# First chunk's convolution taps moved from the tensor engine to the vector engine, with tap semaphore counts and the prologue's projection order reworked

A Trainium2 kernel in raw Bass, reviewed for correctness before it was run.

## The reference

~~~python
import numpy as np
import jax
import jax.numpy as jnp
def _softmax(x, axis=-1):
    return jax.nn.softmax(x, axis=axis)
def _gelu(x):
    return jax.nn.gelu(x, approximate=True)
def _silu(x):
    return jax.nn.silu(x)
def _sigmoid(x):
    return jax.nn.sigmoid(x)
def _layernorm(x, axis=-1, eps=1e-05):
    m = jnp.mean(x, axis=axis, keepdims=True)
    v = jnp.var(x, axis=axis, keepdims=True)
    return (x - m) / jnp.sqrt(v + eps)
def _scatter_add(tgt, idx, src, axis=0):
    return tgt.at[idx].add(src)
def _segment_sum(src, seg, n):
    return jax.ops.segment_sum(src, seg, n)
kernel_name = 'mk_adaln_d1_jaxref_r4_1663d6'
def setup_inputs(seed: int=0):
    np.random.seed(seed)
    _w = jnp.asarray
    def _L0_attn_setup():
        import jax, jax.numpy as jnp
        import numpy as np
        B, L, H = (1, 512, 512)
        E, N, K, R = (1024, 16, 4, 128)
        def _mamba_mixer(hidden_states, in_proj_w, conv_w, conv_b, x_proj_w, dt_proj_w, dt_proj_b, A_log, D, out_proj_w):
            proj = jnp.einsum('blh,eh->ble', hidden_states, in_proj_w)
            h, gate = jnp.split(proj, 2, axis=-1)
            h_c = h.transpose(0, 2, 1)
            h_c = jax.lax.conv_general_dilated(h_c, conv_w, window_strides=(1,), padding=[(K - 1, 0)], feature_group_count=E, dimension_numbers=('NCH', 'OIH', 'NCH'))
            h_c = h_c + conv_b[None, :, None]
            h = jax.nn.silu(h_c).transpose(0, 2, 1)
            ssm = jnp.einsum('ble,pe->blp', h, x_proj_w)
            dt, Bp, Cp = jnp.split(ssm, [R, R + N], axis=-1)
            dt = jax.nn.softplus(jnp.einsum('blr,er->ble', dt, dt_proj_w) + dt_proj_b)
            A = -jnp.exp(A_log)
            dA = jnp.exp(dt[..., None] * A)
            dBu = (dt * h)[..., None] * Bp[:, :, None, :]
            def step(s, xs):
                dA_t, dBu_t = xs
                s = s * dA_t + dBu_t
                return (s, s)
            s0 = jnp.zeros((h.shape[0], E, N), h.dtype)
            _, states = jax.lax.scan(step, s0, (dA.transpose(1, 0, 2, 3), dBu.transpose(1, 0, 2, 3)))
            y = jnp.einsum('lben,bln->ble', states, Cp)
            y = y + h * D
            y = y * jax.nn.silu(gate)
            return jnp.einsum('ble,he->blh', y, out_proj_w)
        key = jax.random.key(seed)
        ks = jax.random.split(key, 8)
        s = 0.02
        inp = {'hidden_states': jax.random.normal(ks[0], (B, L, H), jnp.float32), 'in_proj_w': jax.random.normal(ks[1], (2 * E, H), jnp.float32) * s, 'conv_w': jax.random.normal(ks[2], (E, 1, K), jnp.float32) * s, 'conv_b': jax.random.normal(ks[3], (E,), jnp.float32) * s, 'x_proj_w': jax.random.normal(ks[4], (R + 2 * N, E), jnp.float32) * s, 'dt_proj_w': jax.random.normal(ks[5], (E, R), jnp.float32) * s, 'dt_proj_b': jax.random.normal(ks[6], (E,), jnp.float32) * s, 'A_log': jnp.broadcast_to(jnp.log(jnp.arange(1, N + 1, dtype=jnp.float32))[None, :], (E, N)).copy(), 'D': jnp.ones((E,), jnp.float32), 'out_proj_w': jax.random.normal(ks[7], (H, E), jnp.float32) * s}
        return inp
    _L0_attn_in = _L0_attn_setup()
    def _L0_ffn_setup():
        import math
        import jax, jax.numpy as jnp
        import numpy as np
        DIM = 512
        RANK = 8
        B, T = (4, 1024)
        def _orthogonal(key, n):
            a = jax.random.normal(key, (n, n), dtype=jnp.float32)
            q, r = jnp.linalg.qr(a)
            q = q * jnp.sign(jnp.diagonal(r))[None, :]
            return q
        key = jax.random.key(seed)
        kx, kf = jax.random.split(key)
        x = jax.random.normal(kx, (B, T, DIM), dtype=jnp.float32)
        fkeys = jax.random.split(kf, RANK)
        factors = jnp.stack([_orthogonal(fkeys[r], DIM) * (r + 1) ** (-0.5) for r in range(RANK)])
        bias = jnp.zeros((DIM,), dtype=jnp.float32)
        return {'x': x, 'factors': factors, 'bias': bias}
    _L0_ffn_in = _L0_ffn_setup()
    _L0_c = _w((lambda *s: np.random.randn(*s).astype(np.float32) * 0.05)(2, 512))
    _L0_wmod = _w((lambda *s: np.random.randn(*s).astype(np.float32) * 0.05)(512, 6 * 512) * 512 ** (-0.5))
    _d = {'L0_attn_hidden_states': _L0_attn_in['hidden_states'], 'L0_attn_in_proj_w': _L0_attn_in['in_proj_w'], 'L0_attn_conv_w': _L0_attn_in['conv_w'], 'L0_attn_conv_b': _L0_attn_in['conv_b'], 'L0_attn_x_proj_w': _L0_attn_in['x_proj_w'], 'L0_attn_dt_proj_w': _L0_attn_in['dt_proj_w'], 'L0_attn_dt_proj_b': _L0_attn_in['dt_proj_b'], 'L0_attn_A_log': _L0_attn_in['A_log'], 'L0_attn_D': _L0_attn_in['D'], 'L0_attn_out_proj_w': _L0_attn_in['out_proj_w'], 'L0_ffn_factors': _L0_ffn_in['factors'], 'L0_ffn_bias': _L0_ffn_in['bias'], 'L0_c': _L0_c, 'L0_wmod': _L0_wmod}
    _x0 = _d['L0_attn_hidden_states']
    _d['L0_attn_hidden_states'] = jax.random.normal(jax.random.fold_in(jax.random.key(seed), 1), (2, 2048, 512), dtype=_x0.dtype)
    del _x0
    return _d
def reference(L0_attn_hidden_states, L0_attn_in_proj_w, L0_attn_conv_w, L0_attn_conv_b, L0_attn_x_proj_w, L0_attn_dt_proj_w, L0_attn_dt_proj_b, L0_attn_A_log, L0_attn_D, L0_attn_out_proj_w, L0_ffn_factors, L0_ffn_bias, L0_c, L0_wmod):
    def _L0_attn_ref(hidden_states, in_proj_w, conv_w, conv_b, x_proj_w, dt_proj_w, dt_proj_b, A_log, D, out_proj_w):
        import jax, jax.numpy as jnp
        import numpy as np
        B, L, H = (1, 512, 512)
        E, N, K, R = (1024, 16, 4, 128)
        def _mamba_mixer(hidden_states, in_proj_w, conv_w, conv_b, x_proj_w, dt_proj_w, dt_proj_b, A_log, D, out_proj_w):
            proj = jnp.einsum('blh,eh->ble', hidden_states, in_proj_w)
            h, gate = jnp.split(proj, 2, axis=-1)
            h_c = h.transpose(0, 2, 1)
            h_c = jax.lax.conv_general_dilated(h_c, conv_w, window_strides=(1,), padding=[(K - 1, 0)], feature_group_count=E, dimension_numbers=('NCH', 'OIH', 'NCH'))
            h_c = h_c + conv_b[None, :, None]
            h = jax.nn.silu(h_c).transpose(0, 2, 1)
            ssm = jnp.einsum('ble,pe->blp', h, x_proj_w)
            dt, Bp, Cp = jnp.split(ssm, [R, R + N], axis=-1)
            dt = jax.nn.softplus(jnp.einsum('blr,er->ble', dt, dt_proj_w) + dt_proj_b)
            A = -jnp.exp(A_log)
            dA = jnp.exp(dt[..., None] * A)
            dBu = (dt * h)[..., None] * Bp[:, :, None, :]
            def step(s, xs):
                dA_t, dBu_t = xs
                s = s * dA_t + dBu_t
                return (s, s)
            s0 = jnp.zeros((h.shape[0], E, N), h.dtype)
            _, states = jax.lax.scan(step, s0, (dA.transpose(1, 0, 2, 3), dBu.transpose(1, 0, 2, 3)))
            y = jnp.einsum('lben,bln->ble', states, Cp)
            y = y + h * D
            y = y * jax.nn.silu(gate)
            return jnp.einsum('ble,he->blh', y, out_proj_w)
        return _mamba_mixer(hidden_states, in_proj_w, conv_w, conv_b, x_proj_w, dt_proj_w, dt_proj_b, A_log, D, out_proj_w)
    def _L0_ffn_ref(x, factors, bias):
        import math
        import jax, jax.numpy as jnp
        import numpy as np
        DIM = 512
        RANK = 8
        B, T = (4, 1024)
        def _orthogonal(key, n):
            a = jax.random.normal(key, (n, n), dtype=jnp.float32)
            q, r = jnp.linalg.qr(a)
            q = q * jnp.sign(jnp.diagonal(r))[None, :]
            return q
        rank = factors.shape[0]
        mixed = jnp.einsum('btd,rde->bte', x, factors)
        mixed = mixed / math.sqrt(rank) + bias
        return mixed
    x = L0_attn_hidden_states
    mod = (_silu(L0_c) @ L0_wmod).reshape(L0_c.shape[0], 6, 1, -1)
    sa, ca, ga, sb, cb, gb = (mod[:, 0], mod[:, 1], mod[:, 2], mod[:, 3], mod[:, 4], mod[:, 5])
    ga = (2 * (ga >= 0) - 1) * jnp.maximum(jnp.abs(ga), 0.25)
    gb = (2 * (gb >= 0) - 1) * jnp.maximum(jnp.abs(gb), 0.25)
    h = _layernorm(x, axis=-1) * (1 + ca) + sa
    x = x + ga * _L0_attn_ref(h, L0_attn_in_proj_w, L0_attn_conv_w, L0_attn_conv_b, L0_attn_x_proj_w, L0_attn_dt_proj_w, L0_attn_dt_proj_b, L0_attn_A_log, L0_attn_D, L0_attn_out_proj_w)
    h = _layernorm(x, axis=-1) * (1 + cb) + sb
    x = x + gb * _L0_ffn_ref(h, L0_ffn_factors, L0_ffn_bias)
    return x
_drawn_inputs = setup_inputs
def setup_inputs(seed=0):
    import zlib
    import numpy as np
    out = dict(_drawn_inputs(seed))
    spreads = {'L0_attn_D': (1.0, 0.2), 'L0_ffn_bias': (0.0, 0.1)}
    factors = {}
    for name, (base, spread) in spreads.items():
        noise = np.random.default_rng([zlib.crc32(name.encode()), seed]).standard_normal(out[name].shape)
        drawn = base * np.exp(spread * noise) if base else spread * noise
        out[name] = jnp.asarray(drawn.astype(out[name].dtype))
    for name, factor in factors.items():
        out[name] = (out[name] * factor).astype(out[name].dtype)
    return out
~~~

## The kernel before

This version passed the check below.

Parts that the change does not touch are left out, as marked.

~~~python
from contextlib import ExitStack
import itertools
import math
import concourse.bass as bass
from concourse import mybir
F32 = mybir.dt.float32
ALU = mybir.AluOpType
ACT = mybir.ActivationFunctionType
P = 128
BATCH, SEQ, DIM = 2, 2048, 512
E, N, TAPS, RANK_DT = 1024, 16, 4, 128
RANK = 8
EPS = 1e-5
ROWS = 256
LB = ROWS // P
CHUNKS = BATCH * SEQ // ROWS
KD = DIM // P
KE = E // P
PAIRS = KE // 2
UNITS = N * PAIRS
STEPS = UNITS // 2
BANKS = 3
QUAD = 4
QUADS = UNITS // QUAD
UB_RING = 3
D_RING = 3
DVE_TAPS = 1
PE_TAPS = range(DVE_TAPS, TAPS - 1)
TAP_STEPS = 2 * DVE_TAPS
H_RING = 3
H_LATE = 3
M_AT = (2, 1)
IN_AT = ((2, 3, 4, 5, 7, 8, 9, 10), (2, 3, 4, 5, 8, 9, 10, 11))
TAP_AT = ({5: 0, 7: 1, 10: 2, 12: 3}, {5: 0, 7: 1, 11: 2, 13: 3})
ADD_AT = ({6: 0, 8: 1, 11: 2, 13: 3}, {6: 0, 8: 1, 12: 2, 14: 3})
SILU_AT = ({7: 0, 9: 1, 12: 2, 14: 3}, {8: 0, 10: 1, 14: 2, 16: 3})
P_RING = 8
U_PAIRS = 3
H_TILES, Z_TILES = 3, 3
DT_PAIRS = 5
EVERY_POOL = (2, 2, 2, 1) * PAIRS
FIRST_POOL = (2, 2, 1, 1, 2, 1, 1, 1, 1, 1, 1, 1, 1, 1, 1, 1)
FOLD_POOL = (2, 2, 1, 1, 1, 1, 2, 1, 2, 2, 2, 1, 2, 2, 1, 1)
PER = CHUNKS // BATCH
POOLED = FIRST_POOL + FOLD_POOL + EVERY_POOL * (CHUNKS - 2)
FINAL = CHUNKS - 1
CONV_B, DT_B, SKIP, A_AT = TAPS, TAPS + 1, TAPS + 2, TAPS + 3
CHAN = A_AT + N
SA, CA, SB, CB = range(4)
STAGED = [0, 1, 3, 4, 2, 5]
HALVES = 2
MODS = 6
A_JOBS, A_FREES, C_JOBS = (6, 6), 4, 7
NORMS = 2 + LB
SEAM_COLUMNS, SEAM_ADDS = PAIRS + 1, PAIRS
def wait(eng, sem, value):
    if value > 0:
        eng.wait_ge(sem, value)
def parts(unit):
    return unit // N, unit % N
def quad_of(unit):
    return unit // QUAD, unit % QUAD
def closes_pair(quad):
    return quad % (N // QUAD) == N // QUAD - 1
def on_pool(quad):
    return range(POOLED[quad]) if closes_pair(quad) else range(QUAD - POOLED[quad], QUAD)
def on_dve(unit):
    quad, i = quad_of(unit)
    return i not in on_pool(quad)
def ends_pool(unit):
    quad, i = quad_of(unit)
    return i == on_pool(quad)[-1]
def freed_at(unit):
    if not on_dve(unit):
        return unit
    return (unit | 1) + (0.6 if unit % 2 else 0.5)
def count(flags):
    return list(itertools.accumulate(int(flag) for flag in flags))
ALL_UNITS = range(UNITS * CHUNKS)
DVE_COUNT = count(on_dve(u) for u in ALL_UNITS)
FREED = sorted(ALL_UNITS, key=freed_at)
CARRIED_COUNT = dict(zip(FREED, count(on_dve(u) or ends_pool(u) for u in FREED)))
def seam_count(c):
    return c - c // PER
def seamed_count(quad):
    c, g = quad // QUADS, quad % QUADS
    return QUADS * (seam_count(c) - 1) + g + 1
def products_after(unit):
    return DVE_COUNT[unit]
def carries_after(unit):
    return CARRIED_COUNT[unit]
def bank_table():
    banks = []
    for unit in ALL_UNITS:
        banks.append(unit if unit < BANKS else banks[FREED[unit - BANKS]])
    return banks
def slot_table():
    slots, slot = [], 0
    for k in POOLED:
# ... lines 100 to 102 left out
        slot += k
    return slots
FIRST_SLOT = slot_table()
def slots_of(quad):
    return range(FIRST_SLOT[quad], FIRST_SLOT[quad] + POOLED[quad])
def turned_before(quad):
    before = quad - 1
    while before >= 0 and set(slots_of(quad)).isdisjoint(slots_of(before)):
        before -= 1
    return before + 1
def build(nc, x, win_m, xp_t, dt_t, wo_t, chan, cond_t, wmod, factors, bias, out):
    x_rows = x.rearrange("b (n t p) d -> b n p t d", t=LB, p=P)
# ... lines 115 to 120 left out
    ffn_dram = nc.dram_tensor("ffn_scratch", (HALVES, P, 2 * DIM), F32).ap()
    wo_dram = nc.dram_tensor("wo_scratch", (PAIRS, P, 2 * DIM), F32).ap()
    bc_dram = nc.dram_tensor("bc_scratch", (2, 2, N * ROWS), F32).ap()
    with ExitStack() as ctx:
        def sb(name, shape):
            return ctx.enter_context(nc.sbuf_tensor(name, shape, F32))
        def bank(name):
            return ctx.enter_context(nc.psum_tensor(name, [P, 512], F32))
        def sem(name):
            return ctx.enter_context(nc.semaphore(name))
# ... lines 131 to 137 left out
        ch = sb("ch", [P, KE, CHAN])
        conv = sb("conv", [P, KE, TAPS + 1])
        tap_diag = sb("tap_diag", [P, len(PE_TAPS), KE, P])
        decay_rate = sb("decay_rate", [P, KE, N])
# ... lines 142 to 148 left out
        hT = [sb(f"hT{i}", [P, KD, ROWS]) for i in range(H_RING)]
        pre_z = sb("pre_z", [P, 2 * 2 * (TAPS - 1 + ROWS)])
        pre = [pre_z[:, i * 2 * (TAPS - 1 + ROWS):(i + 1) * 2 * (TAPS - 1 + ROWS)].rearrange("p (j r) -> p j r", j=2)
               for i in range(2)]
        hist = [sb(f"hist{i}", [P, KE, TAPS - 1]) for i in range(BATCH)]
        tanh_s = sb("tanh_s", [P, 512])
        hc = sb("hc", [P, KE, ROWS])
# ... lines 156 to 201 left out
        xa_loaded, bn_a, stats_a, norm_a, z_a = sem("xa_loaded"), sem("bn_a"), sem("stats_a"), sem("norm_a"), sem("z_a")
        pre_made, tap_done, tapped, diag_made, tanh_h_made, skip_made = sem("pre_made"), sem("tap_done"), sem("tapped"), sem("diag_made"), sem("tanh_h_made"), sem("skip_made")
        pair_read = sem("pair_read")
        dt_made, u_made = sem("dt_made"), sem("u_made")
# ... lines 206 to 232 left out
        def wait_u(eng, pairs):
            if pairs == 1:
                eng.wait_ge(u_first, 1)
            else:
                wait(eng, u_made, pairs - 1)
        def rounds(one_round):
            for c in range(CHUNKS):
                one_round(c, c % 2, (c + 1) // 2 if c + 1 < CHUNKS else None, (c - 1) // 2 if c else None)
        @block.sync
        def _(sp):
# ... lines 243 to 249 left out
            def load_b(c, par, h):
                if c:
                    sp.wait_ge(ub_made, QUADS * c - 2 * (1 - h) - 1)
                    wait(sp, column_made, SEAM_COLUMNS * seam_count(c - 1))
                sp.wait_ge(bc_stored, 16 * c + 16)
                n0 = h * N // 2
                src = bc_dram[par, 0:1, n0 * ROWS:(n0 + N // 2) * ROWS].to_broadcast([P, N * ROWS // 2])
                sp.dma_start(b_all[:, n0:n0 + N // 2, :].rearrange("p n r -> p (n r)"), src).then_inc(b_loaded[h], 16)
            def load_c(c, par, h):
                if c:
                    sp.wait_ge(multiplied, products_after(UNITS * c - (1 if h else N // 2 + 1)))
                    sp.wait_ge(pooled, QUADS * c - 2 * (1 - h))
                sp.wait_ge(bc_stored, 16 * c + 16)
# ... lines 263 to 328 left out
            def load_xc(c):
                if c == 0:
                    sp.wait_ge(ffn_scaled, HALVES)
                wait(sp, out_stored, 16 * c)
                sp.dma_start(xc[:, :, :], rows_of(x_rows, c)).then_inc(xc_loaded, 16)
            def load_xa(c):
# ... lines 335 to 403 left out
        def _(pool):
# ... lines 405 to 416 left out
            def deviations(c, mv, nrm, done, normed, used):
                pool.wait_ge(done, c + 1)
                wait(pool, used, c)
                pool.tensor_tensor(nrm[:, 0, :], mv[:, :, 1], small[:, 1, :], ALU.add).then_inc(normed, 1)
                pool.wait_ge(normed, NORMS * c + 1)
# ... lines 422 to 442 left out
            def make_ub(quad):
# ... lines 444 to 449 left out
                if q == 0 and n % (N // 2) == 0 or quad == 1:
                    pool.wait_ge(b_loaded[2 * n // N], 16 * c + 16)
                wait(pool, scanned, QUAD * (quad - UB_RING + 1))
                pool.tensor_tensor(ub[:, slot, :, :, :],
                                   u[:, (PAIRS * c + q) % U_PAIRS, :, :].unsqueeze(1).to_broadcast([P, QUAD, 2, ROWS]),
# ... lines 455 to 470 left out
            def add_factor(r):
                pool.wait_ge(ffn_loaded, 16)
                wait(pool, fac_added, 16 * (r - 1))
                pool.dma_start(ffn[:, :, :], fac_v[r], accum_op=ALU.add).then_inc(fac_added, 16)
            def keep_wo(i):
                if i == 0:
                    pool.wait_ge(wo_loaded, 16)
                    pool.wait_ge(rows_made, BATCH)
                wait(pool, wo_stored, 16 * i)
                pool.tensor_tensor(spare[2], wo[:, 2 * i:2 * i + 2, :], ga[:, 1:2, :].to_broadcast([P, 2, DIM]),
                                   ALU.mult).then_inc(wo_kept, 1)
# ... lines 482 to 485 left out
            def keep_ffn(i):
                if i == 0:
                    pool.wait_ge(fac_added, 16 * (RANK - 1))
                    pool.wait_ge(rows_made, 2 * BATCH)
                    pool.wait_ge(c_full[1], 2)
                wait(pool, ffn_stored, 16 * i)
                pool.tensor_tensor(spare[0], ffn[:, 2 * i:2 * i + 2, :], gb[:, 1:2, :].to_broadcast([P, 2, DIM]),
                                   ALU.mult).then_inc(ffn_kept, 1)
# ... lines 494 to 556 left out
        def _(act):
            def keep_carry(unit):
# ... lines 559 to 561 left out
                if on_dve(unit):
                    act.wait_ge(multiplied, products_after(unit))
                    src = decay[bank_of[unit]][:, :].rearrange("p (j r) -> p j r", j=2)[:, :, ROWS - 1]
                    dst = kept[:, n, 2 * q:2 * q + 2]
                else:
                    act.wait_ge(scanned, unit + 1)
                    if not ends_pool(unit):
                        return
                    src = state_p[:, FIRST_SLOT[quad]:FIRST_SLOT[quad] + k, :, ROWS - 1]
                    dst = kept[:, n + 1 - k:n + 1, 2 * q:2 * q + 2]
# ... lines 572 to 594 left out
            def modulate(src, dst, j, b, shift, scale):
                for i in range(2):
                    k = 2 * j + i
                    last = act.activation(dst[:, k, :], src[:, i * ROWS:(i + 1) * ROWS], ACT.Identity,
                                          bias=mods[:, shift, k, b:b + 1], scale=mods[:, scale, k, b:b + 1])
                return last
            def z_before(c):
                normalize(c, nrm_a, xa, xa, norm_a, z_a)
            def modulate_before(c, j):
                act.wait_ge(a_full[j], A_JOBS[j] * c + 1)
                if c >= H_RING:
                    act.wait_ge(c_full[0], C_JOBS * (c - H_RING + 1))
                    act.wait_ge(c_full[1], C_JOBS * (c - H_RING + 1))
                modulate(bank_a[j], hT[c % H_RING], j, c // PER, SA, CA).then_inc(a_free[j], 1)
            def copy_h(c, q):
                i, bk = q % 2, h_lane(c, q)
                h = bk[:, :].rearrange("p (j r) -> p j r", j=2)
                pair = slice(2 * q, 2 * q + 2)
                act.wait_ge(a_full[i], A_JOBS[i] * c + 2 + q // 2)
                if c >= 3:
                    act.wait_ge(c_full[0], C_JOBS * (c - 3) + 6)
                    act.wait_ge(c_full[1], C_JOBS * (c - 3) + 6)
                wait(act, tapped, PAIRS * c + q - 1)
                step = 3 * (PAIRS * c + q)
                act.activation(pre[i][:, :, 0:TAPS - 1], hist[c // PER][:, pair, :], ACT.Copy).then_inc(h_copied, 1)
                act.activation(pre[i][:, :, TAPS - 1:], h, ACT.Copy).then_inc(h_copied, 1)
                act.wait_ge(h_copied, step + 1)
                act.activation(hist[c // PER][:, pair, :], h[:, :, ROWS - TAPS + 1:], ACT.Copy).then_inc(h_copied, 1)
                act.wait_ge(h_copied, step + 3)
                for j in range(2):
                    e = 2 * q + j
                    last = act.activation(h[:, j, :], h[:, j, :], ACT.Identity,
                                          bias=conv[:, e, TAPS:TAPS + 1], scale=conv[:, e, TAPS - 1:TAPS])
                last.then_inc(pre_made, 1)
            def tanh_before(c, q):
                act.wait_ge(tapped, PAIRS * c + q + 1)
                if q == 0 and (c >= 2):
                    act.wait_ge(c_free[1], C_JOBS * (c - 2) + 2)
                if q:
                    act.wait_ge(a_free[(q - 1) % 2], A_FREES * c + 2 + (q - 1) // 2)
                act.activation(tanh_s[:, :], h_lane(c, q)[:, :], ACT.Tanh).then_inc(tanh_h_made, 1)
            def skip(c, q):
                pair = PAIRS * c + q
                act.wait_ge(a_free[q % 2], A_FREES * c + 2 + q // 2)
                wait(act, skip_turned, pair - 1)
                for j in range(2):
                    e = 2 * q + j
                    last = act.activation(skipped[:, q % 2, j, :], hc[:, e, :], ACT.Identity, scale=ch[:, e, SKIP:SKIP + 1])
                last.then_inc(skip_made, 1)
            def copy_y(pair):
                c, q = pair // PAIRS, pair % PAIRS
                act.wait_ge(turned_p, N // QUAD * (pair + 1))
                act.wait_ge(turned_d, products_after(N * (pair + 1) - 1))
                if pair == 0:
                    act.wait_ge(stage_used[0], len(STAGED) // 2)
                if c:
                    act.wait_ge(c_full[q % 2], C_JOBS * (c - 1) + 3 + q // 2)
                elif q == 2:
                    act.wait_ge(wo_scaled, PAIRS)
                act.activation(y_rows[:, :, 2 * q * P:2 * (q + 1) * P], y_bank[:, :].rearrange("p (t e) -> p t e", t=LB),
# ... lines 655 to 658 left out
            def copy_bc(c):
                act.wait_ge(a_full[1], A_JOBS[1] * c + 4)
                wait(act, bc_stored, 16 * c)
                act.activation(bc_s[:, :], bank_a[1][0:2 * N, 0:ROWS], ACT.Copy).then_inc(a_free[1], 1)
            def soft_dt(c, q):
# ... lines 664 to 667 left out
                wait_u(act, pair - DT_PAIRS + 1)
                wait(act, decay_made, N * (pair - DT_PAIRS + 1))
                for j in range(2):
                    e, src = 2 * q + j, bank_a[q % 2][:, j * ROWS:(j + 1) * ROWS]
                    last = act.activation(dt[:, pair % DT_PAIRS, j, :], src, ACT.Softplus, bias=ch[:, e, DT_B:DT_B + 1])
                last.then_inc(dt_made, 1)
            def add_seam(quad):
                c, g = quad // QUADS, quad % QUADS
                q, n = QUAD * g // N, QUAD * g % N
                act.wait_ge(ub_made, quad)
                act.wait_ge(seam_added, SEAM_ADDS * (seam_count(c) - 1) + (min(q, 2) + 1 if q or n >= N // 2 else 0) + 1)
                act.activation(ub[:, quad % UB_RING, :, 1, 0], seam[c % 2][:, n:n + QUAD, q], ACT.Copy).then_inc(ub_seamed, 1)
            def make_column(c, q, ns=slice(0, N)):
                pair = PAIRS * c + q
                act.wait_ge(u_made, pair)
                if q == 0:
                    act.wait_ge(b_loaded[2 * ns.start // N], 16 * c + 16)
                wait(act, seam_added, SEAM_ADDS * (seam_count(c) - 1))
                act.activation(column[:, ns, q], b_all[:, ns, 0], ACT.Identity,
                               scale=u[:, pair % U_PAIRS, 1, 0:1]).then_inc(column_made, 1)
            def seam_decays(c, par, half):
                act.wait_ge(dt_made, PAIRS * c + 2 * half + 2)
                wait(act, ub_seamed, QUADS * seam_count(c - 2))
                for q in (2 * half, 2 * half + 1):
                    e, slot = 2 * q + 1, (PAIRS * c + q) % DT_PAIRS
                    last = act.activation(seam[par][:, :, q], decay_rate[:, e, :], ACT.Exp, scale=dt[:, slot, 1, 0:1])
                last.then_inc(seam_decay, 1)
            def tanh_gate(c, q):
                act.wait_ge(c_full[q % 2], C_JOBS * c + q // 2 + 1)
                if q == 0:
                    act.wait_ge(bc_stored, 16 * (c + 2))
                    act.wait_ge(a_full[0], A_JOBS[0] * (c + 2))
                    act.wait_ge(a_full[1], A_JOBS[1] * (c + 2))
                if q:
                    act.wait_ge(c_free[(q - 1) % 2], C_JOBS * c + (q - 1) // 2 + 1)
                act.activation(tanh_s[:, :], bank_c[q % 2][:, :], ACT.Tanh, scale=0.5).then_inc(tanh_g_made, 1)
            def tanh_gate_last(q):
                act.wait_ge(a_full[q % 2], a_jobs + q // 2 + 1)
                if q == 0:
                    act.wait_ge(bc_stored, 16 * CHUNKS)
                    act.wait_ge(a_full[1], a_jobs)
                    act.wait_ge(c_free[1], C_JOBS * (FINAL - 1) + 2)
                else:
                    act.wait_ge(a_free[(q - 1) % 2], a_frees + (q - 1) // 2 + 1)
                act.activation(tanh_s[:, :], bank_a[q % 2][:, :], ACT.Tanh, scale=0.5).then_inc(tanh_g_made, 1)
            def z_after(c):
                if c + 2 < CHUNKS:
                    act.wait_ge(tapped, PAIRS * (c + 3))
                normalize(c, nrm_c, xc, z2, norm_c, z_c)
            def modulate_after(c, j):
                act.wait_ge(c_full[j], C_JOBS * c + 6)
                if j == 0:
                    act.wait_ge(c_full[1], C_JOBS * c + 2)
                if c == 0:
                    act.wait_ge(ffn_stored, 16 * HALVES)
                modulate(bank_c[j], hT[c % H_RING], j, c // PER, SB, CB).then_inc(c_free[j], 1)
            def rows_absolute(i, factor):
                for b in range(BATCH):
                    act.wait_ge(rows_sign, BATCH * i + b + 1)
                    act.activation(bank_c[b][:, :], bank_c[b][:, :], ACT.Abs, scale=2.0 * factor).then_inc(rows_abs, 1)
            act.wait_ge(small_loaded, 32)
            act.activation(decay_rate[:, :, :], ch[:, :, A_AT:], ACT.Exp).then_inc(rate_exp, 1)
            act.activation(cond_s[:, :, :], cond[:, :, :], ACT.Tanh, scale=0.5).then_inc(cond_tanh, 1)
            z_before(0)
            act.wait_ge(consts_made, 2)
            act.wait_ge(mods_made, 2)
            modulate_before(0, 0)
            modulate_before(0, 1)
            copy_h(0, 0)
# ... lines 737 to 746 left out
            def one_round(c, par, la, lc):
                for s in range(STEPS):
                    a = s - H_LATE if c == 0 else s
                    step = STEPS * c + s
                    pair = 2 * step // N
# ... lines 752 to 830 left out
        def _(pe):
            def turn_skip(pair):
                pe.wait_ge(skip_made, pair + 1)
                wait(pe, y_copied, pair)
                for j in range(2):
                    for t in range(LB):
# ... lines 837 to 840 left out
            def turn_state(tile, last_of_pair):
                for j in range(2):
                    for t in range(LB):
                        at = (2 * t + j) * P
                        last = pe.matmul(y_bank[:, at:at + P], tile[:, j, t * P:(t + 1) * P], ident[:, :],
                                         start=False, stop=last_of_pair, is_transpose=True, skip_group_check=True)
                return last
            def turn_on_dve(unit):
                if on_dve(unit):
# ... lines 850 to 865 left out
            def turn_states(step):
                quad = step // 2
                first = quad % (N // QUAD) == 0
                if step % 2 and first:
                    turn_skip(quad // (N // QUAD))
                    turn_on_dve(2 * step - 2)
                if step % 2 or not first:
                    if step:
                        turn_on_dve(2 * step - 1)
                    turn_on_dve(2 * step)
            def turn_x(c, j):
                pe.wait_ge(z_a, c + 1)
                wait(pe, a_free[j], A_FREES * c)
                wait(pe, dt_made, PAIRS * c)
                for i in range(2):
                    for t in range(LB):
                        k = 2 * j + i
                        last = pe.transpose(bank_a[j][:, i * ROWS + t * P:i * ROWS + (t + 1) * P],
                                            xa[:, t, k * P:(k + 1) * P], ident[:, :])
                last.then_inc(a_full[j], 1)
            def project_in(dst, tile, hTc, j):
                for k in range(KD):
                    last = pe.matmul(dst[:, j * ROWS:(j + 1) * ROWS], tile[:, k, :], hTc[:, k, :],
                                     start=(k == 0), stop=(k == KD - 1))
                return last
            def add_tap(c, q):
                if c == 0 and q == 0:
                    pe.wait_ge(diag_made, len(PE_TAPS))
                pe.wait_ge(tap_done, TAP_STEPS * (PAIRS * c + q + 1))
                for j in range(2):
                    for i, k in enumerate(PE_TAPS):
                        last = pe.matmul(h_lane(c, q)[:, j * ROWS:(j + 1) * ROWS], tap_diag[:, i, 2 * q + j, :],
                                         pre[q % 2][:, j, k:k + ROWS], start=False, stop=(k == TAPS - 2),
                                         skip_group_check=True)
                last.then_inc(tapped, 1)
            def project_h(c, q, j):
                if j == 0 and c == 0 and q >= 2:
                    pe.wait_ge(mods_made, 2)
                elif j == 0:
                    pe.wait_ge(a_free[q % 2], A_FREES * c + 1 + q // 2)
                    if q == 0:
                        pe.wait_ge(a_free[1], A_FREES * c + 1)
                i = KE * c + 2 * q + j
                pe.wait_ge(h_loaded[i % H_TILES], 16 * (i // H_TILES + 1))
                for k in range(KD):
                    last = pe.matmul(h_lane(c, q)[:, j * ROWS:(j + 1) * ROWS], win_h[i % H_TILES][:, k, :], hT[c % H_RING][:, k, :],
                                     start=(k == 0 and j == 0), stop=(k == KD - 1), skip_group_check=True)
                last.then_inc(a_full[q % 2] if j else h_used, 1)
            def project_dt(c, q):
                if c == 0:
                    pe.wait_ge(a_free[q % 2], A_FREES * c + 2 + q // 2)
                elif q == 0:
                    pe.wait_ge(a_free[0], A_FREES * c + 3)
                    pe.wait_ge(a_free[1], A_FREES * c + 2)
                elif q == PAIRS - 1:
                    pe.wait_ge(a_free[1], A_FREES * c + 3)
                for k in (2 * q, 2 * q + 1):
                    last = pe.matmul(bank_a[0][:, 0:ROWS], xp[:, k, 0:RANK_DT], hc[:, k, :], start=(k == 0), stop=(k == KE - 1))
                if q == PAIRS - 1:
                    last.then_inc(a_full[0], 1)
            def project_b_c(c, q):
                if c == 0 and q >= 2:
                    pe.wait_ge(a_free[q % 2], A_FREES * c + 2 + q // 2)
# ... lines 929 to 942 left out
            def project_gate(c, q, j):
                if j == 0:
                    wait(pe, c_free[q % 2], C_JOBS * c + q // 2)
                i = KE * c + 2 * q + j
                pe.wait_ge(z_loaded[i % Z_TILES], 16 * (i // Z_TILES + 1))
                last = project_in(bank_c[q % 2], win_z[i % Z_TILES], hT[c % H_RING], j)
                last.then_inc(c_full[q % 2] if j else z_used, 1)
            def turn_sums(c, q):
                pe.wait_ge(y_copied, PAIRS * c + q + 1)
# ... lines 952 to 998 left out
            def project_gate_last(q, j):
                if j == 0 and q < 2:
                    pe.wait_ge(a_free[q], a_frees)
                    pe.wait_ge(dt_made, PAIRS * CHUNKS)
                elif j == 0:
                    pe.wait_ge(a_free[q % 2], a_frees + 1)
                i = KE * FINAL + 2 * q + j
                pe.wait_ge(z_loaded[i % Z_TILES], 16 * (i // Z_TILES + 1))
                made = project_in(bank_a[q % 2], win_z[i % Z_TILES], hT[FINAL % H_RING], j)
                made.then_inc(a_full[q % 2] if j else z_used, 1)
            def turn_sums_last(q):
                pe.wait_ge(y_copied, PAIRS * FINAL + q + 1)
# ... lines 1011 to 1017 left out
            def project_out_last(t, q):
# ... lines 1019 to 1021 left out
                for k in (2 * q, 2 * q + 1):
                    made = pe.matmul(bank_c[t][:, :], yg[:, k, t * P:(t + 1) * P], wo[:, k, :],
                                     start=(k == 0), stop=(k == KE - 1))
                made.then_inc(c_full[t] if q == PAIRS - 1 else sums_out, 1)
            def turn_z_last(t):
                pe.wait_ge(z_l, t + 1)
# ... lines 1028 to 1054 left out
            def mod_rows(j, b):
                pe.wait_ge(stage_loaded[j % 2], 16 * (j // 2 + 1))
                if j == 4:
                    pe.wait_ge(prep, 4)
                    pe.wait_ge(mods_made, b + 3)
                else:
                    pe.wait_ge(rows_made, b + 1)
                for k in range(KD):
                    last = pe.matmul(bank_c[b][:, :], cond_all[:, k, b, :], staged[j % 2][:, k, :],
                                     start=(k == 0), stop=(k == KD - 1))
                if b == BATCH - 1:
                    last.then_inc(stage_used[j % 2], 1)
            pe.wait_ge(prep, 2)
            row_mods(0)
            pe.wait_ge(consts_made, 2)
            turn_x(0, 0)
            turn_x(0, 1)
            row_mods(1)
            turn_mods(0)
            turn_mods(1)
            for q in range(PAIRS):
                project_h(0, q, 0)
                project_h(0, q, 1)
                if q:
                    add_tap(0, q - 1)
            pe.wait_ge(xp_loaded, 32)
            project_dt(0, 0)
            add_tap(0, PAIRS - 1)
            project_dt(0, 1)
            project_b_c(0, 0)
            project_b_c(0, 1)
            for q in range(2, PAIRS):
                project_b_c(0, q)
                project_dt(0, q)
            spread_b(0)
            expand_dt(0, 0)
            expand_dt(0, 1)
            spread_b(1)
            expand_dt(0, 2)
            expand_dt(0, 3)
            row_mods(2)
            row_mods(3)
            def one_round(c, par, la, lc):
                for s in range(STEPS):
                    a = s - H_LATE if c == 0 else s
                    if la is not None and a in ADD_AT[c > 0]:
                        add_tap(c + 1, ADD_AT[c > 0][a])
                    turn_closing(STEPS * c + s)
                    if lc is not None and s == 1:
                        project_gate(c - 1, 2, 1)
                    if lc is not None and s == 25:
                        ffn_bias(c - 1, 1)
                        project_ffn(c - 1, 1, (0,))
                    if la is not None and c and s == 9:
                        project_h(c + 1, 2, 1)
                    if la is not None and s == 17:
                        project_dt(c + 1, 1)
                    turn_states(STEPS * c + s)
                    if c == 0:
# ... lines 1114 to 1121 left out
                    if la is not None:
                        if c == 0 and s == 3:
                            turn_x(1, 0)
                            turn_x(1, 1)
                        if a in IN_AT[c > 0] and (c == 0 or s != 9):
                            i = IN_AT[c > 0].index(a)
                            project_h(c + 1, i // 2, i % 2)
                        if s in (16, 18, 19):
                            project_dt(c + 1, s - 16)
                        if s in (18, 19):
                            project_b_c(c + 1, s - 18)
                        if s == 20:
                            project_b_c(c + 1, 2)
                            project_b_c(c + 1, 3)
                        if s in (22, 23, 26, 27):
                            expand_dt(c + 1, s - 22 - 2 * (s // 26))
# ... lines 1138 to 1164 left out
                    if la is not None:
                        if 28 <= s <= 31:
                            project_gate(c, (s - 28) // 2, s % 2)
                    else:
                        if s in (17, 18, 20, 22):
                            q = {17: 0, 18: 1, 20: 2, 22: 3}[s]
# ... lines 1171 to 1201 left out
        def _(dve):
            def scan(unit):
# ... lines 1204 to 1208 left out
                if unit < QUAD:
                    dve.wait_ge(ub_first, unit + 1)
                elif i == 0 and quad // QUADS % PER:
                    dve.wait_ge(ub_seamed, seamed_count(quad))
                elif i == 0:
                    dve.wait_ge(ub_made, quad)
                if on_dve(unit):
                    dst = bk[:, :]
                else:
                    if i == on_pool(quad)[0]:
                        wait(dve, turned_p, turned_before(quad))
                    dst = state_p[:, FIRST_SLOT[quad] + i - on_pool(quad)[0], :, :].rearrange("p j r -> p (j r)")
                dve.tensor_tensor_scan(dst, bk[:, :],
                                       ub[:, quad % UB_RING, i, :, :].rearrange("p j r -> p (j r)"),
                                       carried_in[:, n, 2 * q:2 * q + 1], ALU.mult, ALU.add).then_inc(scanned, 1)
            def multiply_c(unit):
                if not on_dve(unit):
                    return
                n, i, bk = unit % N, products_after(unit) - 1, decay[bank_of[unit]]
                if unit < QUAD:
                    dve.wait_ge(c_first, 16)
                elif unit % UNITS < N:
                    dve.wait_ge(c_loaded[2 * n // N], 16 * (unit // UNITS) + 16)
                wait(dve, turned_d, i - D_RING + 1)
                dve.wait_ge(scanned, unit + 1)
                dve.tensor_tensor(sc_d[:, i % D_RING, :, :], bk[:, :].rearrange("p (j r) -> p j r", j=2),
                                  c_all[:, n:n + 1, :].to_broadcast([P, 2, ROWS]), ALU.mult).then_inc(multiplied, 1)
            def stats(c, src, stat, bn, used):
                wait(dve, used, c)
                for t in range(LB):
                    last = dve.bn_stats(stat[:, t, :], src[:, t, :])
                last.then_inc(bn, 1)
            def means(c, stat, mv, bn, done, normed):
                dve.wait_ge(bn, c + 1)
                wait(dve, normed, NORMS * c)
                for t in range(LB):
                    last = dve.bn_aggr(mv[:, t, :], stat[:, t, :])
                last.then_inc(done, 1)
            def shifts(c, mv, nrm, normed):
                dve.wait_ge(normed, NORMS * c + 2)
                for t in range(LB):
                    dve.tensor_scalar(nrm[:, 1, t:t + 1], mv[:, t, 0:1], nrm[:, 0, t:t + 1], -1.0,
                                      ALU.mult, ALU.mult).then_inc(normed, 1)
            def stats_before(c):
                dve.wait_ge(xa_loaded, 16 * c + 16)
                stats(c, xa, stat_a, bn_a, stats_a)
            def taps(c, q):
                bk = h_lane(c, q)
                dve.wait_ge(pre_made, PAIRS * c + q + 1)
                for k in range(DVE_TAPS):
                    for j in range(2):
                        e, part = 2 * q + j, bk[:, j * ROWS:(j + 1) * ROWS]
                        if k:
                            dve.wait_ge(tap_done, TAP_STEPS * (PAIRS * c + q) + 2 * (k - 1) + j + 1)
                        dve.scalar_tensor_tensor(out=part, in0=pre[q % 2][:, j, k:k + ROWS], scalar=conv[:, e, k:k + 1],
                                                 in1=part, op0=ALU.mult, op1=ALU.add).then_inc(tap_done, 1)
            def silu_before(c, q):
                dve.wait_ge(tanh_h_made, PAIRS * c + q + 1)
                wait(dve, skip_made, PAIRS * (c - 1) + q + 1)
                wait_u(dve, PAIRS * (c - 1) + q + 1)
                dve.scalar_tensor_tensor(out=hc[:, 2 * q:2 * q + 2, :].rearrange("p k r -> p (k r)"), in0=tanh_s[:, :],
                                         scalar=1.0, in1=h_lane(c, q)[:, :], op0=ALU.add,
                                         op1=ALU.mult).then_inc(a_free[q % 2], 1)
            def silu_gate(c, q):
                if q == 0 and c:
                    dve.wait_ge(c_full[1], C_JOBS * (c - 1) + 5)
                dve.wait_ge(tanh_g_made, PAIRS * c + q + 1)
                dve.scalar_tensor_tensor(out=yg[:, 2 * q:2 * q + 2, :].rearrange("p k r -> p (k r)"), in0=tanh_s[:, :],
                                         scalar=1.0, in1=bank_c[q % 2][:, :], op0=ALU.add,
                                         op1=ALU.mult).then_inc(c_free[q % 2], 1)
            def silu_gate_last(q):
                if q == 0:
                    dve.wait_ge(c_full[1], C_JOBS * (FINAL - 1) + 5)
                dve.wait_ge(tanh_g_made, PAIRS * FINAL + q + 1)
                dve.scalar_tensor_tensor(out=yg[:, 2 * q:2 * q + 2, :].rearrange("p k r -> p (k r)"), in0=tanh_s[:, :],
# ... lines 1284 to 1310 left out
            def copy_mods(i, kind):
                dve.wait_ge(mods_turned, i + 1)
                dst = mods[:, kind, :, :].rearrange("p k b -> p (k b)")
                one = 1.0 if kind in (CA, CB) else 0.0
                dve.tensor_scalar(dst, bank_c[i % 2][:, 0:KD * BATCH], one, None, ALU.add).then_inc(mods_made, 1)
            def copy_mod_rows(i):
# ... lines 1317 to 1340 left out
            dve.tensor_scalar(cond_h[:, :, :], cond_s[:, :, :], 0.5, None, ALU.mult).then_inc(prep, 1)
            dve.tensor_scalar(conv[:, :, :], ch[:, :, 0:TAPS + 1], 0.5, None, ALU.mult).then_inc(prep, 1)
            stats_before(0)
            means(0, stat_a, mv_a, bn_a, stats_a, norm_a)
# ... lines 1345 to 1366 left out
            def one_round(c, par, la, lc):
                for s in range(STEPS):
                    unit = UNITS * c + 2 * s
                    a = s - H_LATE if c == 0 else s
                    scan(unit)
                    if c + 2 < CHUNKS and s == 25:
# ... lines 1373 to 1450 left out
def kernel(**inputs):
# ... lines 1452 to 1466 left out
    args = [nc.dram_tensor(k, v.shape, mybir.dt.from_np(v.dtype), kind="ExternalInput").ap() for k, v in arrays.items()]
    out = nc.dram_tensor("out", (BATCH, SEQ, DIM), F32, kind="ExternalOutput").ap()
# ... lines 1469 to 1472 left out
~~~

## The change

For chunk 0 the three early convolution taps all run on VectorE as in-place multiply-adds on the PSUM lane, so the prologue no longer makes a round trip through TensorE or waits for the diagonal tap matrices. Later chunks keep one tap on VectorE and two on TensorE. `tap_start` gives the uneven `tap_done` counts, and `tapped` now counts from chunk 1. With the `add_tap` calls gone from the prologue, the dt and B/C projections of chunk 0 are interleaved pair by pair.

~~~diff
--- before.py
+++ after.py
@@ -25,9 +25,8 @@
 UB_RING = 3
 D_RING = 3
 DVE_TAPS = 1
 PE_TAPS = range(DVE_TAPS, TAPS - 1)
-TAP_STEPS = 2 * DVE_TAPS
 H_RING = 3
 H_LATE = 3
 M_AT = (2, 1)
 IN_AT = ((2, 3, 4, 5, 7, 8, 9, 10), (2, 3, 4, 5, 8, 9, 10, 11))
@@ -57,8 +56,12 @@
     if value > 0:
         eng.wait_ge(sem, value)
 def parts(unit):
     return unit // N, unit % N
+def dve_taps(c):
+    return DVE_TAPS if c else TAPS - 1
+def tap_start(c, q):
+    return 2 * (PAIRS * c + q) * DVE_TAPS + 2 * (TAPS - 1 - DVE_TAPS) * (PAIRS if c else q)
 def quad_of(unit):
     return unit // QUAD, unit % QUAD
 def closes_pair(quad):
     return quad % (N // QUAD) == N // QUAD - 1
@@ -613,9 +616,12 @@
                 act.wait_ge(a_full[i], A_JOBS[i] * c + 2 + q // 2)
                 if c >= 3:
                     act.wait_ge(c_full[0], C_JOBS * (c - 3) + 6)
                     act.wait_ge(c_full[1], C_JOBS * (c - 3) + 6)
-                wait(act, tapped, PAIRS * c + q - 1)
+                if c == 0 and q >= 2 or c == 1 and q < 2:
+                    act.wait_ge(tap_done, tap_start(0, (q - 2) % PAIRS) + 2 * (TAPS - 1))
+                elif c:
+                    act.wait_ge(tapped, PAIRS * (c - 1) + q - 1)
                 step = 3 * (PAIRS * c + q)
                 act.activation(pre[i][:, :, 0:TAPS - 1], hist[c // PER][:, pair, :], ACT.Copy).then_inc(h_copied, 1)
                 act.activation(pre[i][:, :, TAPS - 1:], h, ACT.Copy).then_inc(h_copied, 1)
                 act.wait_ge(h_copied, step + 1)
@@ -626,9 +632,12 @@
                     last = act.activation(h[:, j, :], h[:, j, :], ACT.Identity,
                                           bias=conv[:, e, TAPS:TAPS + 1], scale=conv[:, e, TAPS - 1:TAPS])
                 last.then_inc(pre_made, 1)
             def tanh_before(c, q):
-                act.wait_ge(tapped, PAIRS * c + q + 1)
+                if c:
+                    act.wait_ge(tapped, PAIRS * (c - 1) + q + 1)
+                else:
+                    act.wait_ge(tap_done, tap_start(0, q) + 2 * (TAPS - 1))
                 if q == 0 and (c >= 2):
                     act.wait_ge(c_free[1], C_JOBS * (c - 2) + 2)
                 if q:
                     act.wait_ge(a_free[(q - 1) % 2], A_FREES * c + 2 + (q - 1) // 2)
@@ -711,9 +720,9 @@
                     act.wait_ge(a_free[(q - 1) % 2], a_frees + (q - 1) // 2 + 1)
                 act.activation(tanh_s[:, :], bank_a[q % 2][:, :], ACT.Tanh, scale=0.5).then_inc(tanh_g_made, 1)
             def z_after(c):
                 if c + 2 < CHUNKS:
-                    act.wait_ge(tapped, PAIRS * (c + 3))
+                    act.wait_ge(tapped, PAIRS * (c + 2))
                 normalize(c, nrm_c, xc, z2, norm_c, z_c)
             def modulate_after(c, j):
                 act.wait_ge(c_full[j], C_JOBS * c + 6)
                 if j == 0:
@@ -888,11 +897,11 @@
                     last = pe.matmul(dst[:, j * ROWS:(j + 1) * ROWS], tile[:, k, :], hTc[:, k, :],
                                      start=(k == 0), stop=(k == KD - 1))
                 return last
             def add_tap(c, q):
-                if c == 0 and q == 0:
+                if c == 1 and q == 0:
                     pe.wait_ge(diag_made, len(PE_TAPS))
-                pe.wait_ge(tap_done, TAP_STEPS * (PAIRS * c + q + 1))
+                pe.wait_ge(tap_done, tap_start(c, q) + 2 * DVE_TAPS)
                 for j in range(2):
                     for i, k in enumerate(PE_TAPS):
                         last = pe.matmul(h_lane(c, q)[:, j * ROWS:(j + 1) * ROWS], tap_diag[:, i, 2 * q + j, :],
                                          pre[q % 2][:, j, k:k + ROWS], start=False, stop=(k == TAPS - 2),
@@ -1074,19 +1083,14 @@
             turn_mods(1)
             for q in range(PAIRS):
                 project_h(0, q, 0)
                 project_h(0, q, 1)
-                if q:
-                    add_tap(0, q - 1)
             pe.wait_ge(xp_loaded, 32)
-            project_dt(0, 0)
-            add_tap(0, PAIRS - 1)
-            project_dt(0, 1)
-            project_b_c(0, 0)
-            project_b_c(0, 1)
-            for q in range(2, PAIRS):
+            for q in range(PAIRS - 1):
+                project_dt(0, q)
                 project_b_c(0, q)
-                project_dt(0, q)
+            project_b_c(0, PAIRS - 1)
+            project_dt(0, PAIRS - 1)
             spread_b(0)
             expand_dt(0, 0)
             expand_dt(0, 1)
             spread_b(1)
@@ -1254,13 +1258,13 @@
                 stats(c, xa, stat_a, bn_a, stats_a)
             def taps(c, q):
                 bk = h_lane(c, q)
                 dve.wait_ge(pre_made, PAIRS * c + q + 1)
-                for k in range(DVE_TAPS):
+                for k in range(dve_taps(c)):
                     for j in range(2):
                         e, part = 2 * q + j, bk[:, j * ROWS:(j + 1) * ROWS]
                         if k:
-                            dve.wait_ge(tap_done, TAP_STEPS * (PAIRS * c + q) + 2 * (k - 1) + j + 1)
+                            dve.wait_ge(tap_done, tap_start(c, q) + 2 * (k - 1) + j + 1)
                         dve.scalar_tensor_tensor(out=part, in0=pre[q % 2][:, j, k:k + ROWS], scalar=conv[:, e, k:k + 1],
                                                  in1=part, op0=ALU.mult, op1=ALU.add).then_inc(tap_done, 1)
             def silu_before(c, q):
                 dve.wait_ge(tanh_h_made, PAIRS * c + q + 1)
~~~

## The check

The check is the build for the chip, then a run in the instruction-level simulator with its race detector on. The run must end, and the outputs must be finite and agree with the reference within bounds. The ways it can end:

A. it passes
B. a data race: two accesses to the same memory (SBUF, PSUM or DRAM) that nothing orders, a PSUM bank conflict among them
C. a semaphore race: a wait that different increments can meet, or an increment or clear that is not ordered with a wait and can change what the wait sees
D. deadlock or hang: instructions wait on each other for ever, whether the build finds the cycle, the simulator stops, or the run times out
E. NaN or inf turns up in an output or on the way
F. wrong values: finite, but they differ from the reference by more than the check allows
G. a read of memory that was never written or still holds another tile's data, or an access out of bounds
H. the build refuses the kernel: no space, an operand or instruction that the hardware rules do not allow, or a check of the builder such as low-precision accumulation
I. the chip stops the program with an error

## The review, before the run

**`tap_done` counts.** VectorE is the only incrementer. Chunk 0 adds 6 per pair, so `tap_start(0, q)` is 6q and the chunk ends at 24. Later chunks add 2 per pair: `tap_start(1, 0)` = 8 + 16 = 24, and `tap_start(2, 0)` = 32. Both agree. Inside `taps`, k=1 waits for start+1 and start+2, and k=2 for start+3 and start+4. Each is the previous write of the same half, so the in-place read-after-write is ordered.

**`tapped` counts.** Only TensorE increments it, four per chunk from chunk 1, ending at 60. `tanh_before(1, 0)` waits for 1. `z_after(c)` waits for 4(c+2), which is the end of chunk c+2; the largest is c=13, 60. No visible wait exceeds the supply.

**`pre` ring of two.** `copy_h(0, 2)` waits for 6 and `copy_h(0, 3)` for 12. `copy_h(1, 0)` waits for 18 and `copy_h(1, 1)` for 24, the chunk-0 readers of the same slot. `copy_h(1, 2)` waits for `tapped` 1, and `copy_h(2, 0)` for 3, which is pair (1, 2). TensorE waits on `tap_done` before its taps, so VectorE's read is covered too. Safe.

**Operands and numerics.** Taps 1 and 2 have the form tap 0 already had: SBUF `pre`, one PSUM tensor input, a [P, 1] scalar from `conv`. `conv` carries the 0.5 factor for every tap. `pre` has ROWS+3 columns, so k=2 stays in bounds.

**`diag_made`.** The wait moves to the first remaining use, `c == 1 and q == 0`. Safe.

**Deadlock.** The new ACT waits depend on VectorE taps that the old waits needed anyway. No chunk-0 SiLU needs TensorE after `project_h`. No cycle is visible.

**Chunk-0 lanes.** `project_h` waits on `a_free[q % 2]` for pairs 0 and 1, and on `mods_made` for pairs 2 and 3. Pairs 0 and 1 therefore sit in `bank_a[0]` and `bank_a[1]`, and pairs 2 and 3 in `bank_c`. `bank_a[1]` holds pair 1's activations until `silu_before(0, 1)` raises `a_free[1]` to 2.

**Reordered projections: the least trustworthy place.** `copy_bc` reads `bank_a[1][0:2 * N, 0:ROWS]`, so `project_b_c` accumulates there. Before the change, TensorE ran `project_dt(0, 0)`, `project_dt(0, 1)`, then `project_b_c(0, 0)`. `project_dt(0, 1)` waits for `a_free[1] >= 2`, and that wait also protected `bank_a[1]`.

The new loop issues `project_dt(0, 0)`, `project_b_c(0, 0)`, then `project_dt(0, 1)`. `project_dt(0, 0)` waits only for `a_free[0] >= 2`, the SiLU of pair 0. The visible guard in `project_b_c` is `if c == 0 and q >= 2:`, which skips q=0. That condition fits the old order exactly, where pairs 0 and 1 were covered by the preceding dt projections.

At that point `tanh_before(0, 1)` also starts on `a_free[0] >= 2`. ACT then reads `bank_a[1]`, and VectorE reads it again in `silu_before(0, 1)`, while TensorE writes partitions 0–31, columns 0–255 of the same bank. Nothing visible orders them. The Trainium skill's PSUM page says a TensorE write and another engine's access to one bank and quadrant collide, reads included. The first matmul of the group would also overwrite pair 1's values.

The `hc` inputs are not the problem, because pair 0 is ready after `project_dt(0, 0)`. The later calls are covered: `project_b_c(0, 1)` follows `project_dt(0, 1)`, and q=2 and q=3 wait for themselves.

The remaining doubt is the omitted rest of `project_b_c`. In later rounds, `project_b_c(c + 1, 0)` precedes `project_dt(c + 1, 3)`, so it may carry a q=0 wait on `a_free[1]`. If that branch also covers c=0, the new order is safe. The old order made such a wait unnecessary in chunk 0, and a wait for pair 3 there would have defeated that order.

Chances: A 0.27, B 0.62, C 0.02, D 0.03, E 0.01, F 0.03, G 0.01, H 0.005, I 0.005.

Forecast: B.

## The result

The version failed with a data race.

~~~text
PsumBankConflict: PSUM bank conflict (core 0): PE WRITE(bank_a1) and the earlier Activation READ(bank_a1) both use PSUM bank 5, partitions 0-31, and nothing orders them: the earlier instruction is Activation instruction #25 and engine PE is only synchronized with Activation instructions through #19. Two engines may not access one 2048-byte PSUM bank within the same 32-partition quadrant at the same time, reads included and whether or not their bytes overlap (here partitions 0-127 on Activation and 0-31 on PE): the bank is one single-ported RAM per partition and the hardware does not arbitrate. On trn2 the NEFF runs to completion and NRT reports TRAINIUM_NC_ERROR_TYPE_PSUM_COLLISION (NRT_EXEC_COMPLETED_WITH_ERR, code 1004), a colliding read can return corrupted data and a colliding Activation or DVE write is mostly dropped; measured for every pairing of a PE write, an Activation read or write and a DVE read or write in one block, clean across quadrants and across banks. Order the two with a semaphore wait, or put them on different banks. (neuron-cc's scheduler fences such pairs, in a pass concourse does not run; Tile serializes the accesses to each PSUM bank.)
Prior Instruction I-3092 : ACT Activation wait:S[a_free0]>=2 out=[dt.float32@tanh_s_set:[[512, 128], [1, 512]]] in=[dt.float32@bank_a1_set:[[512, 128], [1, 512]], 0, 1, 0] func=ActivationFunctionType.Tanh  update:S[tanh_h_made]++1
Current Instruction I-11694 :  PE Matmult out=[dt.float32@bank_a1_set:[[512, 32], [1, 256]]] in=[dt.float32@hc_set:[[2048, 128], [1, 256]], dt.float32@xp_set+128:[[1280, 128], [1, 32]]] start_tensor_calc=True stop_tensor_calc=False tile_size=(128, 32) tile_position=(0, 0) 
~~~

## The repair

A later version passed the same check. Against the failing version:

~~~diff
--- before.py
+++ after.py
@@ -1079,23 +1079,25 @@
             turn_x(0, 0)
             turn_x(0, 1)
             row_mods(1)
             turn_mods(0)
             turn_mods(1)
             for q in range(PAIRS):
                 project_h(0, q, 0)
                 project_h(0, q, 1)
             pe.wait_ge(xp_loaded, 32)
-            for q in range(PAIRS - 1):
+            project_dt(0, 0)
+            project_dt(0, 1)
+            project_b_c(0, 0)
+            project_b_c(0, 1)
+            for q in range(2, PAIRS):
+                project_b_c(0, q)
                 project_dt(0, q)
-                project_b_c(0, q)
-            project_b_c(0, PAIRS - 1)
-            project_dt(0, PAIRS - 1)
             spread_b(0)
             expand_dt(0, 0)
             expand_dt(0, 1)
             spread_b(1)
             expand_dt(0, 2)
             expand_dt(0, 3)
             row_mods(2)
             row_mods(3)
             def one_round(c, par, la, lc):
~~~

## Why

**The fault.** Chunk 0's prologue on TensorE was reordered into one loop:

`for q in range(PAIRS - 1):` with `project_dt(0, q)` followed by `project_b_c(0, q)`.

So `project_b_c(0, 0)` now comes before `project_dt(0, 1)`. Before the change, both dt projections came first.

The B/C projection accumulates in `bank_a[1]`, partitions 0-31, columns 0-255; `copy_bc` reads it from there. Before that, in chunk 0, the bank holds pair 1's convolution result. It is finished with when `silu_before(0, 1)` raises `a_free[1]`. `modulate_before(0, 1)` has already raised that semaphore to 1, so the SiLU makes it 2.

In chunk 0 `project_dt` waits with `pe.wait_ge(a_free[q % 2], A_FREES * c + 2 + q // 2)`:

- q=0 waits for `a_free[0]` >= 2, which is pair 0's SiLU.
- q=1 waits for `a_free[1]` >= 2, which is pair 1's SiLU.

The second wait is there because the projection reads pair 1's `hc`. It also shielded `bank_a[1]` from every B/C matmul issued after it. The guard printed in `project_b_c`, `if c == 0 and q >= 2:`, skips pairs 0 and 1 and so relies on that order.

**Order of events.** `silu_before(0, 0)` raises `a_free[0]` to 2. Two engines may then go on:

- ScalarE, in `tanh_before(0, 1)`, waits for `a_free[0]` >= 2 and reads all of `bank_a[1]`.
- TensorE passes `project_dt(0, 0)` and starts `project_b_c(0, 0)`, which writes the same bank.

The tool's message matches on both sides. The earlier instruction is a Tanh from `bank_a1` into `tanh_s` with `wait:S[a_free0]>=2`. In the visible code only c=0, q=1 gives a Tanh that wait.

The later one is a matmul with `start_tensor_calc=True` from the start of `hc` and from `xp_set+128`. Those are the 32 columns that follow the 128 dt columns, hence B and C at k=0. TensorE was synchronized with Activation only through #19, and the read is #25.

`silu_before(0, 1)` on VectorE reads the bank later still and is equally unprotected by the visible lines. The message names one pair only.

**The repair.** It puts `project_dt(0, 0)` and `project_dt(0, 1)` ahead of `project_b_c(0, 0)` again. TensorE then waits for `a_free[1]` >= 2 before the first write. `silu_before(0, 1)` raises that count only after waiting for `tanh_h_made` >= 2, so one wait covers both ScalarE's read and VectorE's. This is a real ordering and not a silenced check.

The rest of the repair's hunk does not bear on the fault. Issuing `project_b_c(0, 2)` before `project_dt(0, 2)` is harmless either way, because both wait for `a_free[0]` >= 3. Pair 3's order is the same in both versions.

The repair leaves the other edits as they were: `tap_start`, the renumbered `tapped` waits, the later `diag_made` wait, and the removed prologue `add_tap` calls. The repaired version passed with them, so they do not cause the failure by themselves.

Two narrower cures, both not run: move only `project_dt(0, 1)` ahead of `project_b_c(0, 0)`, or put `pe.wait_ge(a_free[1], 2)` before `project_b_c(0, 0)`.

**Not settled.** Whether the two accesses really overlapped in time is not shown; the checker reports missing order. How the outputs would have differed is not shown either.

## On a chip

Yes, it could do harm on a chip: by the Trainium skill's PSUM page, a TensorE write and a ScalarE read on one bank and quadrant at once end the run with status 1004, and the read can return wrong data. By the code, even without an exact overlap, the first B/C matmul can overwrite pair 1's values on partitions 0-31 before the Tanh or the SiLU has read them. Whether the timing would bring either about was not run on a chip.

## The review in hindsight

The review was right in letter and in cause. The step that decided it was to ask what each wait of the old order protected besides its own operand: "`project_dt(0, 1)` waits for `a_free[1] >= 2`, and that wait also protected `bank_a[1]`." It then replayed the new order and saw that "`project_dt(0, 0)` waits only for `a_free[0] >= 2`", the same event that releases `tanh_before(0, 1)`.

It named the engine pair, the bank, and partitions 0–31 with columns 0–255, and the tool reported those; VectorE's read, which the review named as well, is not in the message. It read `if c == 0 and q >= 2:` as a guard written for the old order, which the run bore out.

The remaining 0.27 for a pass rested on a possible q=0 wait on `a_free[1]` in the unseen part of `project_b_c`. The run shows that no such wait covered chunk 0. No step that bears on the verdict was wrong.

## What to carry to other kernels

When calls on one engine are reordered, list for each call the waits that earlier calls made on its behalf: a wait written for one operand may also be what frees the PSUM bank that the next call overwrites. A guard that skips some trips, such as one for `q >= 2`, deserves the question of which earlier wait covers the skipped trips and whether that wait still comes first. For PSUM, ask it for every engine that reads or writes the bank, because two engines' accesses to one bank and quadrant must be ordered, reads included.
